# A change to a kernel

A Trainium2 kernel in raw Bass. Each change is traced through the code before it is run; then its result is given, and at the end why.

## The inputs

From the reference program:

~~~python
kernel_name = 'mk_adaln_ffn_d1_seqx_r4_a2b83c'
_drawn_inputs = setup_inputs
def setup_inputs(seed: int=0):
    np.random.seed(seed)
    _w = jnp.asarray
    def _rec_inputs():
        import jax
        import jax.numpy as jnp
        _rk = jax.random.key(seed)
        x = -7.109e-05 + 0.9999 * jax.random.normal(jax.random.fold_in(_rk, 1), (32, 64, 512), jnp.float32)
        _lenS = 64 - jax.random.randint(jax.random.fold_in(_rk, 7), (32,), 0, max(1, 64 // 4) + 1, jnp.int32)
        _lenS2 = 64 - jax.random.randint(jax.random.fold_in(_rk, 8), (32,), 0, max(1, 64 // 4) + 1, jnp.int32)
        itok_B_1_198 = jax.random.randint(jax.random.fold_in(_rk, 11), (32,), 1, 199, jnp.int32)
        return (x, itok_B_1_198)
    x, itok_B_1_198 = _rec_inputs()
    def _L0_cond_setup():
        import jax, jax.numpy as jnp
        import numpy as np
        B, C, T = (128, 64, 512)
        S, D = (200, 64)
        key = jax.random.key(seed)
        k1, k2, k3 = jax.random.split(key, 3)
        x = jax.random.normal(k1, (B, C, T), dtype=jnp.float32)
        conditions = jax.random.randint(k2, (B,), 0, S, dtype=jnp.int64)
        weights = jax.random.normal(k3, (S, C, D), dtype=jnp.float32) / jnp.sqrt(jnp.float32(C))
        return {'x': x, 'conditions': conditions, 'weights': weights}
    _L0_cond_all = _L0_cond_setup()
    _L0_cond_in = {k: v for k, v in _L0_cond_all.items() if k in ('weights',)}
    del _L0_cond_all
    def _L0_ffn_setup():
        import jax, jax.numpy as jnp
        import numpy as np
        E = 8
        CAPACITY_FACTOR = 1.25
        B, T, H, I = (4, 256, 512, 352)
        key = jax.random.key(seed)
        k0, k1, k2, k3, k4 = jax.random.split(key, 5)
        x = jax.random.normal(k0, (B, T, H), jnp.float32)
        Wr = jax.random.normal(k1, (E, H), jnp.float32) * 0.02
        Wg = jax.random.normal(k2, (E, I, H), jnp.float32) * 0.02
        Wu = jax.random.normal(k3, (E, I, H), jnp.float32) * 0.02
        Wd = jax.random.normal(k4, (E, H, I), jnp.float32) * 0.02
        return {'x': x, 'Wr': Wr, 'Wg': Wg, 'Wu': Wu, 'Wd': Wd}
    _L0_ffn_all = _L0_ffn_setup()
    _L0_ffn_in = {k: v for k, v in _L0_ffn_all.items() if k in ('Wr', 'Wg', 'Wu', 'Wd')}
    del _L0_ffn_all
    return {'x': x, 'itok_B_1_198': itok_B_1_198, 'L0_cond_weights': _L0_cond_in['weights'], 'L0_ffn_Wr': _L0_ffn_in['Wr'], 'L0_ffn_Wg': _L0_ffn_in['Wg'], 'L0_ffn_Wu': _L0_ffn_in['Wu'], 'L0_ffn_Wd': _L0_ffn_in['Wd']}
def setup_inputs(seed=0):
    import zlib
    import numpy as np
    out = dict(_drawn_inputs(seed))
    spreads = {}
    factors = {'L0_cond_weights': 4.589,
     'L0_ffn_Wr': 5.386,
     'L0_ffn_Wg': 4.656,
     'L0_ffn_Wu': 4.544,
     'L0_ffn_Wd': 4.542}
    for name, (base, spread) in spreads.items():
        noise = np.random.default_rng([zlib.crc32(name.encode()), seed]).standard_normal(out[name].shape)
        drawn = base * np.exp(spread * noise) if base else spread * noise
        out[name] = jnp.asarray(drawn.astype(out[name].dtype))
    for name, factor in factors.items():
        out[name] = (out[name] * factor).astype(out[name].dtype)
    return out
~~~

## The kernel

This version passes the check below. Parts that the changes do not touch are left out, as marked.

~~~python
from contextlib import ExitStack
import concourse.bass as bass
from concourse import mybir
B, C, D, H = 32, 64, 64, 512
N = B * D
S = 200
E, I = 8, 352
TOP = 2
CAP = int(1.25 * (N * TOP / E))
P = 128
TT = N // P
KH = H // P
KI = (I + P - 1) // P
IP = KI * P
IR = I - (KI - 1) * P
TPE = CAP // P
NT = E * TPE
A = TOP * TT
Q = 32
PLACED = B // 2
CQ = P // PLACED
CP = C // CQ
FAR = 100000
UNIT = [(k * 2 * I, (k + 1) * 2 * I) for k in range(KH)] + [(KH * 2 * I, KH * 2 * I + KI * H)]
NU = len(UNIT)
DOWN = UNIT[-1][0]
WC = UNIT[-1][1]
XR = 4
NM = TT // 2
HALF = TT // 2
AQ = 8
BEFORE_RANKS = 4
W0_EARLY = 1
LG = ((0, 3), (3, 5), (5, 7), (7, NM))
GATED = 2 * LG[1][1]
EARLY_PAIRS = 2
WARM_UP = 10
KEEP_WARM = 18
BASE = TPE - 1
WIDE = BASE * P
PART = I - 2 * P
MIX = P - PART
REST = PART - MIX
F32 = mybir.dt.float32
F32R = mybir.dt.float32r
BF16 = mybir.dt.bfloat16
F16 = mybir.dt.float16
# ... lines 48 to 50 left out
ALU = mybir.AluOpType
ACT = mybir.ActivationFunctionType
AX = mybir.AxisListType.X
def build(nc, x, cond, wcond, wr, wgu, wd, out):
    xf_dram = nc.dram_tensor("xf_dram", (N, H), F32, kind="Internal").ap()
    gates_dram = nc.dram_tensor("gates_dram", (N, E), F32, kind="Internal").ap()
    ctx = ExitStack()
    with ctx:
        def sb(name, shape, dt=F32):
            return ctx.enter_context(nc.sbuf_tensor(name, shape, dt))
        def pb(name):
            return ctx.enter_context(nc.psum_tensor(name, [P, 512], F32))
        def pb2(name):
            return ctx.enter_context(nc.psum_tensor(name, [P, 2, 512], F32))
        def sem(name):
            return ctx.enter_context(nc.semaphore(name))
        ident = sb("ident", [P, P])
# ... lines 68 to 71 left out
        iota_q = sb("iota_q", [P, P, AQ], F16)
# ... lines 73 to 111 left out
        xhi = sb("xhi", [P, 3, H], F32R)
        xlo = sb("xlo", [P, 3, H], F32R)
# ... lines 114 to 121 left out
        with nc.sbuf_tensor("x_sb", [P, TT, H], F32) as x_sb,                 nc.sbuf_tensor("xf_sb", [P, TT, H], F32) as xf_sb:
# ... lines 123 to 128 left out
        h4_last = sb("h4_last", [P, WIDE])
        w_rest = sb("w_rest", [P, 2, KH, 2, REST], F32R)
        xg = sb("xg", [P, TPE, H])
# ... lines 132 to 142 left out
        ps_hT, ps_xT, ps_y = bank[7], bank[2], bank[0:2]
        consts = sem("consts")
        CONSTS = 17
        IDENT = 3
        RANKS = 12
# ... lines 148 to 164 left out
        lg_ps = sem("lg_ps")
        top_ok = sem("top_ok")
        sub_ok = sem("sub_ok")
        gates_ok = sem("gates_ok")
        ex_ok = sem("ex_ok")
        route = sem("route")
        xf_ps = sem("xf_ps")
        xf_ok = sem("xf_ok")
        xf_out = sem("xf_out")
        gates_out = sem("gates_out")
        oh_ok = sem("oh_ok")
        rank_ps = sem("rank_ps")
        more_ok = sem("more_ok")
        slot_ok = sem("slot_ok")
        what_ok = sem("what_ok")
        pick_ok = sem("pick_ok")
        oh_clear = sem("oh_clear")
        slot_ps = sem("slot_ps")
        lists_ok = sem("lists_ok")
# ... lines 184 to 189 left out
        xg_in = [sem(f"xg_in{t}") for t in range(TPE)]
        xT_ps = sem("xT_ps")
        xhi_ok = sem("xhi_ok")
        xlo_ok = sem("xlo_ok")
        gu_ps = sem("gu_ps")
        silu_warm = sem("silu_warm")
        silu_ok = sem("silu_ok")
        h_ok = sem("h_ok")
        hT_ps = sem("hT_ps")
        hhi_ok = sem("hhi_ok")
        hlo_ok = sem("hlo_ok")
        y_ps = sem("y_ps")
        rest_clear = sem("rest_clear")
        rest_copy = sem("rest_copy")
        rest_ok = sem("rest_ok")
        acc_ps = sem("acc_ps")
        silu4_ok = sem("silu4_ok")
        prod_ok = sem("prod_ok")
        hhi4_ok = sem("hhi4_ok")
        hlo4_ok = sem("hlo4_ok")
        down_ps = sem("down_ps")
        y_ok = sem("y_ok")
        y_out = [sem(f"y_out{t}") for t in range(TPE)]
        block = ctx.enter_context(nc.Block())
        x_t = x.rearrange("(j p) h -> p j h", p=P)
        xf_t = xf_dram.rearrange("(j p) h -> p j h", p=P)
        TURN_DVE = [1, 2, 5, 6, 9]
        TURN_ACT = [j for j in range(TT) if j not in TURN_DVE]
        def group_of(j):
            return [g for g, (a, b) in enumerate(LG) if a * 2 <= j < b * 2][0]
        def lg_view(a, b):
            banks, first = (ps_lg, 0) if b <= LG[2][1] * 2 else (ps_last, LG[3][0] * 2)
            return (banks[:, :, (a - first) // 2 * E:(b - first) // 2 * E]
                    .rearrange("p o (j e) -> p j o e", e=E))
        def lg_of(j):
            return lg_view(j // 2 * 2, j // 2 * 2 + 2)[:, 0, j % 2, :]
        def gate_up_banks(s):
            return bank[3:5] if s == 1 else bank[5:7]
        def x_buffer(s):
            return 2 if s == TPE - 1 else s % 2
        def passed_over(eng, e, full, short):
            more_there = eng.value_load(more[0:1, e:e + 1])
            with eng.If(more_there > 0):
                full()
            with eng.Else():
                short()
        def turn_bank(e, t):
            return bank[(2, 5, 6, 2)[t]] if e == 1 else (ps_xT, ps_hT)[t % 2]
        MIXED, REMAINDER, GATE_0, UP_0, GATE_1, UP_1 = range(6)
        ACC_BANK = (bank[3], bank[4], bank[5], bank[6], bank[3], bank[4])
        ACCS, SILUS, PRODS, HALVES, DOWNS = 7, 5, 4, 4, 6
        @block.sync
        def _(sp):
            def load_x(m):
                js = slice(m * 2, m * 2 + 2)
                sp.dma_start(x_sb[:, js, :], x_t[:, js, :]).then_inc(x_in[m], 16)
            sp.dma_start(condb[:, :], cond[:, :]).then_inc(cond_in, 16)
            load_x(0)
            load_x(1)
            sp.dma_start(wr_sb[:, :, :], wr[:, :, :]).then_inc(wr_in, 16)
            for m in range(2, NM):
                load_x(m)
            def place(j):
                sp.dma_start(wq[:, j, :], wsel_sb[(j - HALF) * 2 * CQ:(j - HALF + 1) * 2 * CQ, :]
                             .rearrange("q (c d) -> q c d", d=D)).then_inc(placed[group_of(j) - 1], 16)
            sp.wait_ge(wsel_in, 16)
            for j in range(HALF, TT):
                place(j)
            def load_unit(e, u):
                a, b = UNIT[u]
                if u < KH:
                    sp.dma_start(raw[:, a:b], wgu[bass.ds(e, 1), u * P:(u + 1) * P, :]
                                 .rearrange("o p i -> (o p) i")).then_inc(raw_in[u], 16)
                else:
                    full = (KI - 1) * P
                    sp.dma_start(raw[:, a:a + (KI - 1) * H].rearrange("p (c h) -> p c h", c=KI - 1),
                                 wd[bass.ds(e, 1), 0:full, :]
                                 .rearrange("o (c p) h -> p (o c) h", p=P)).then_inc(raw_in[u], 16)
                    sp.dma_start(raw[0:IR, a + (KI - 1) * H:b], wd[bass.ds(e, 1), full:I, :]
                                 .rearrange("o p h -> (o p) h")).then_inc(raw_in[u], 16)
            sp.wait_ge(pad_ok, 1)
            for u in range(KH):
                load_unit(0, u)
            for m in range(NM - 1):
                sp.wait_ge(xf_ok, m * 2 + 2)
                sp.dma_start(xf_t[:, m * 2:m * 2 + 2, :],
                             xf_sb[:, m * 2:m * 2 + 2, :]).then_inc(xf_out, 16)
            for j in range(TT - 2, TT):
                sp.wait_ge(xf_ok, j + 1)
                sp.dma_start(xf_t[:, j:j + 1, :], xf_sb[:, j:j + 1, :]).then_inc(xf_out, 16)
            sp.wait_ge(gates_ok, 2)
            sp.dma_start(gates_dram.rearrange("(j p) e -> p j e", p=P),
                         gate[:, :, :]).then_inc(gates_out, 16)
            load_unit(0, KH)
            sp.wait_ge(xg_in[0], 16)
            for u in range(NU):
                sp.wait_ge(wlo0_ok, u + 1)
                load_unit(1, u)
            for t in range(TPE):
                sp.wait_ge(xg_in[t], 16)
            for q in range(TT // XR):
                rows = slice(q * XR * P, (q + 1) * XR * P)
                sp.dma_start(out[rows, :], x[rows, :]).then_inc(out_init, 16)
            sp.dma_start(out[N:N + CAP, :], x[0:CAP, :]).then_inc(out_init, 16)
            with sp.Fori(2, E) as e:
                for u in range(NU):
                    sp.wait_ge(wlo_ok, (e - 2) * NU + u + 1)
                    load_unit(e, u)
            for t in range(TPE):
                sp.wait_ge(y_out[t], 16 * E)
        @block.gpsimd
        def _(pool):
            nc.gpsimd.iota(row_i[:, :], [[0, 1]], base=0,
                           channel_multiplier=1).then_inc(consts, 1)
            nc.gpsimd.memset(ident[:, :], 0.0).then_inc(consts, 1)
            pool.wait_ge(consts, 2)
            nc.gpsimd.affine_select(out=ident[:, :], in_=ident[:, :], compare_op=ALU.not_equal,
                                    fill=1.0, base=0, pattern=[[-1, P]],
                                    channel_multiplier=1).then_inc(consts, 1)
            pool.wait_ge(cidx_ok, 2)
            nc.gpsimd.indirect_dma_start(
                out=wsel_sb[:, :], out_offset=None,
# ... lines 312 to 314 left out
            for j in range(HALF):
# ... lines 316 to 318 left out
                ).then_inc(row_in[group_of(j)], 16)
            nc.gpsimd.memset(ones[:, :], 1.0).then_inc(consts, 1)
            nc.gpsimd.memset(upper[:, :], 1.0).then_inc(consts, 1)
            pool.wait_ge(consts, IDENT + 2)
            nc.gpsimd.affine_select(out=upper[:, :], in_=upper[:, :], compare_op=ALU.is_ge,
                                    fill=0.0, base=0, pattern=[[1, P]],
                                    channel_multiplier=-1).then_inc(consts, 1)
            nc.gpsimd.iota(iota_e[:, :], [[1, E]], base=0, channel_multiplier=0,
                           allow_small_or_imprecise_dtypes=True).then_inc(consts, 1)
            nc.gpsimd.memset(carry[:, :, :], 1.0).then_inc(consts, 1)
            pool.wait_ge(consts, IDENT + 5)
            nc.gpsimd.tensor_copy(upper_odd[:, :], upper[:, :]).then_inc(consts, 1)
            nc.gpsimd.memset(carry[:, :, 0:1], 0.0).then_inc(consts, 1)
            pool.wait_ge(consts, IDENT + 7)
            nc.gpsimd.memset(upper_odd[0:C, C:P], 0.0).then_inc(consts, 1)
            pool.wait_ge(consts, RANKS - 1)
            nc.gpsimd.memset(upper_odd[C:P, 0:C], 1.0).then_inc(consts, 1)
            pool.wait_ge(consts, RANKS)
            for t, pattern, base, step in (
                    (iota_t[:, :, :], [[1, NT], [0, A]], 0, 0),
                    (number[:, :, :], [[0, NT], [0, TOP], [P, TT]], 1, 1),
                    (iota_q[:, :, :], [[1, P], [0, AQ]], 0, 0),
                    (spare[:, :], [[0, E], [P, TPE]], N, 1)):
                nc.gpsimd.iota(t, pattern, base=base, channel_multiplier=step,
                               allow_small_or_imprecise_dtypes=True).then_inc(consts, 1)
            nc.gpsimd.memset(h_sb[:, I:IP], 0.0).then_inc(consts, 1)
            pool.wait_ge(lists_ok, 1)
            pool.wait_ge(xf_out, 16 * (TT // 2 + 1))
            def gather(n):
                if n >= TPE:
                    pool.wait_ge(xT_ps, n - TPE + 1)
                    if n % TPE == BASE:
                        pool.wait_ge(xg_in[BASE], 16 * (n // TPE))
                nc.gpsimd.indirect_dma_start(
                    out=xg[:, n % TPE, :], out_offset=None, in_=xf_dram[:, :],
                    in_offset=bass.IndirectOffsetOnAxis(ap=src_row[:, n:n + 1], axis=0),
                ).then_inc(xg_in[n % TPE], 16)
            def gather_gates(n):
                if n >= TPE:
                    pool.wait_ge(y_ok, n - TPE + 1)
                    if n % TPE == BASE:
                        pool.wait_ge(gate_in[BASE], 16 * (n // TPE))
                nc.gpsimd.indirect_dma_start(
                    out=gate_g[:, n % TPE, :], out_offset=None, in_=gates_dram[:, :],
                    in_offset=bass.IndirectOffsetOnAxis(ap=src_row[:, n:n + 1], axis=0),
                ).then_inc(gate_in[n % TPE], 16)
            def scatter(n):
                if n % TPE == 0 and n > 0:
                    for q in range(TPE):
                        pool.wait_ge(y_out[q], 16 * (n // TPE))
                pool.wait_ge(y_ok, n + 1)
                nc.gpsimd.indirect_dma_start(
                    out=out[:, :], in_=y_sb[:, n % TPE, :], in_offset=None,
                    out_offset=bass.IndirectOffsetOnAxis(ap=dst_row[:, n:n + 1], axis=0),
                    compute_op=ALU.add,
                ).then_inc(y_out[n % TPE], 16)
            for n in range(TPE):
                gather(n)
            nc.gpsimd.memset(h4_last[PART:P, :], 0.0).then_inc(rest_clear, 1)
            pool.wait_ge(gates_out, 16)
            for n in range(TPE):
                gather_gates(n)
            pool.wait_ge(lists_ok, 2)
            for n in range(TPE, 2 * TPE - 1):
                gather(n)
            pool.wait_ge(out_init, 16 * (TT // XR + 1))
            for n in range(NT):
                if n + 2 * TPE - 1 < NT:
# ... lines 387 to 391 left out
        def _(act):
            def xf_copy(n, s):
                act.wait_ge(xf_ps, n + 1)
                nc.scalar.activation(xf_sb[:, bass.ds(n, 1), 0:H], ps_xf[s][:, :].unsqueeze(1),
                                     ACT.Copy).then_inc(xf_ok, 1)
            for j in TURN_ACT:
                act.wait_ge(tT_ps, j + 1)
                if j >= XR:
                    act.wait_ge(xrT_ps, j // 2 - 1)
                nc.scalar.activation(turned_sb[:, j % XR, :, :],
                                     ps_tT[j % XR][:, :].rearrange("p (k c) -> p k c", k=KH),
                                     ACT.Copy).then_inc(tT_act_ok, 1)
            def w_high(u, half, e):
                a, b = UNIT[u]
                act.wait_ge(raw_in[u], (e + 1) * (16 if u < KH else 32))
                last = nc.scalar.activation(w[:, half, 0, a:b], raw[:, a:b], ACT.Copy)
                if e > 0 and u < KH:
                    last = nc.scalar.activation(w_rest[:, half, u, 0, :],
                                                raw[:, a + 3 * P:a + 3 * P + REST],
                                                ACT.Copy)
                last.then_inc(whi_ok, 1)
            def exps(h):
                act.wait_ge(sub_ok, (1, 3)[h])
                js = (slice(0, GATED), slice(GATED, TT))[h]
                nc.scalar.activation(ex[:, js, :], lg[:, js, :], ACT.Exp).then_inc(ex_ok, 1)
# ... lines 417 to 428 left out
            with act.Fori(2, TT // XR) as i:
                for s in range(XR):
                    xf_copy(i * XR + s, s)
            for u in range(W0_EARLY, KH):
                w_high(u, 0, 0)
            def x_high(s):
                act.wait_ge(xT_ps, s + 1)
                nc.scalar.activation(xhi[:, x_buffer(s), :], ps_xT[:, :],
                                     ACT.Copy).then_inc(xhi_ok, 1)
            def base_x_high(e, t, n):
                act.wait_ge(xT_ps, e * TPE + t + 1)
                nc.scalar.activation(xhi4[:, :, t * P:(t + 1) * P],
                                     turn_bank(e, t)[:, :].rearrange("p (k c) -> p k c", k=KH),
                                     ACT.Copy).then_inc(xhi_ok, n)
            def fifth_x_high(e):
                act.wait_ge(xT_ps, e * TPE + TPE)
                nc.scalar.activation(xhi[:, 2, :], ps_xT[:, :], ACT.Copy).then_inc(xhi_ok, 1)
            def y_scale(e, t, n, ps_ok, count):
                act.wait_ge(ps_ok, count)
                act.wait_ge(y_out[t], e * 16)
                act.wait_ge(gate_in[t], (e + 1) * 16)
                nc.scalar.activation(y_sb[:, t, :], ps_y[(e * TPE + t) % 2][:, :], ACT.Copy,
                                     scale=gate_g[:, t, e:e + 1]).then_inc(y_ok, n)
            def first_expert(s, n):
                is_last = s + n == TPE
                if is_last:
                    base_x_high(1, 0, n)
                else:
                    x_high(s + 1)
                act.wait_ge(gu_ps, s + 1)
                nc.scalar.activation(g_sb[:, 0:I], gate_up_banks(s)[0][:, 0:I],
                                     ACT.Silu).then_inc(silu_ok, n)
                for t in range(s, s + n):
                    if t >= 1:
                        w_high(t - 1, 1, 1)
                act.wait_ge(hT_ps, s + 1)
                nc.scalar.activation(hhi[:, x_buffer(s), :], ps_hT[:, 0:IP],
                                     ACT.Copy).then_inc(hhi_ok, n)
                if s > 0:
                    y_scale(0, s - 1, 1, y_ps, s)
                if is_last:
                    for t in range(1, BASE):
                        base_x_high(1, t, 1)
                    y_scale(0, s, n, y_ps, s + 1)
            def h_high(c, n):
                source = h4_last if c == KI - 1 else h4
                nc.scalar.activation(hhi4[:, c, :], source[:, :], ACT.Copy).then_inc(hhi4_ok, n)
            def expert(e):
                half = e % 2
                acc, silu, prod, down = [each * (e - 1) for each in (ACCS, SILUS, PRODS, DOWNS)]
                def next_w_high(u):
                    if e + 1 < E:
                        w_high(u, 1 - half, e + 1)
# ... lines 482 to 503 left out
                def rest(n):
                    act.wait_ge(acc_ps, acc + GATE_1 + 1)
                    nc.scalar.activation(g_sb[:, :], ACC_BANK[GATE_1][:, :],
                                         ACT.Silu).then_inc(silu4_ok, n)
                    if n == 1:
                        fifth_x_high(e)
                    next_w_high(3)
                    act.wait_ge(prod_ok, prod + 3)
                    h_high(1, n)
                    if n == 1:
                        act.wait_ge(acc_ps, acc + ACCS)
                        nc.scalar.activation(g_sb[:, 0:I], ACC_BANK[GATE_0][:, 0:I],
                                             ACT.Silu).then_inc(silu4_ok, 1)
                    if e + 1 < E:
                        base_x_high(e + 1, 0, n)
                        base_x_high(e + 1, 1, 1)
                    y_scale(e, 0, 1, down_ps, down + 1)
                    if e + 1 < E:
                        base_x_high(e + 1, 2, 1)
                    y_scale(e, 1, 1, down_ps, down + 2)
                    if e + 1 < E:
                        base_x_high(e + 1, 3, 1)
                    y_scale(e, 2, 1, down_ps, down + 3)
                    if n == 1:
                        act.wait_ge(down_ps, down + 4)
                        nc.scalar.activation(hhi[:, 2, :], ps_hT[:, 0:IP],
                                             ACT.Copy).then_inc(hhi4_ok, 1)
                        y_scale(e, 3, 1, down_ps, down + 5)
                        y_scale(e, 4, 1, down_ps, down + 6)
                    else:
                        y_scale(e, 3, 2, down_ps, down + 4)
                passed_over(act, e, lambda: rest(1), lambda: rest(2))
            act.wait_ge(consts, IDENT)
            nc.scalar.activation(g_sb[:, 0:1], ident[:, 0:1], ACT.Silu).then_inc(silu_warm, 1)
            x_high(0)
            w_high(KH, 0, 0)
            act.wait_ge(silu_warm, 1)
            act.wait_ge(more_ok, 1)
            for s in range(BASE - 1):
                first_expert(s, 1)
            def with_fifth():
                first_expert(BASE - 1, 1)
                first_expert(BASE, 1)
            passed_over(act, 0, with_fifth, lambda: first_expert(BASE - 1, 2))
# ... lines 548 to 550 left out
        def _(dve):
# ... lines 552 to 568 left out
            def link(ins):
                chain[0] += 1
                ins.then_inc(route, 1)
                dve.wait_ge(route, chain[0])
            def turn_copy(j):
                dve.wait_ge(tT_ps, j + 1)
                if j >= XR:
                    dve.wait_ge(xrT_ps, j // 2 - 1)
                nc.vector.tensor_copy(
                    turned_sb[:, j % XR, :, :],
                    ps_tT[j % XR][:, :].rearrange("p (k c) -> p k c", k=KH)).then_inc(tT_dve_ok, 1)
            def xrT_copy(m):
                dve.wait_ge(xrT_ps, m + 1)
                nc.vector.tensor_copy(xrT[:, m % 2, :], ps_xrT[:, 0:2 * P]).then_inc(xrT_ok, 1)
            def xr_sum(m):
                dve.wait_ge(xr_ps, m + 1)
                parts = ps_xr[:, 0:2 * P].rearrange("p (j k c) -> p j c k", j=2, k=KH)
                nc.vector.reduce_sum(xr[:, m * 2:m * 2 + 2, :], parts[:, :, 0:E, :],
                                     AX).then_inc(xr_ok, 1)
            def top_two(g):
                dve.wait_ge(lg_ps, g + 1)
                tiles_of = range(LG[g][0] * 2, LG[g][1] * 2)
                for j in tiles_of:
                    last = nc.vector.max(v8[:, j, :], lg_of(j))
                link(last)
                for j in tiles_of:
                    last = nc.vector.max_index(i8[:, j, :], v8[:, j, :], lg_of(j))
                last.then_inc(top_ok, 1)
                dve.wait_ge(top_ok, g + 1)
            top = i8[:, :, 0:TOP].rearrange("p j c -> p c j")
            def one_hot(h):
                js = slice(h * HALF, (h + 1) * HALF)
                wide = [P, E, TOP, HALF]
                nc.vector.tensor_tensor(
                    oh.rearrange("p e (c j) -> p e c j", c=TOP)[:, :, :, js],
                    iota_e[:, :].unsqueeze(2).unsqueeze(3).broadcast_to(wide),
                    top[:, :, js].unsqueeze(1).broadcast_to(wide),
                    ALU.is_equal).then_inc(oh_ok, 1)
# ... lines 607 to 616 left out
            def subtract(a, b):
                nc.vector.tensor_tensor(lg[:, a:b, :].rearrange("p (j o) e -> p j o e", o=2),
                                        lg_view(a, b),
                                        v8[:, a:b, 0:1].rearrange("p (j o) e -> p j o e", o=2)
                                        .broadcast_to([P, (b - a) // 2, 2, E]),
                                        ALU.subtract).then_inc(sub_ok, 1)
            def gates(h):
                a, b = ((0, GATED), (GATED, TT))[h]
                dve.wait_ge(ex_ok, h + 1)
                link(nc.vector.reduce_sum(sm[:, a:b], ex[:, a:b, :], AX))
                link(nc.vector.reciprocal(sm[:, a:b], sm[:, a:b]))
                nc.vector.tensor_tensor(gate[:, a:b, :], ex[:, a:b, :],
                                        sm[:, a:b].unsqueeze(2).broadcast_to([P, b - a, E]),
                                        ALU.mult).then_inc(gates_ok, 1)
# ... lines 631 to 647 left out
            def flat(t):
                return t[:, :, :].rearrange("p e a -> p (e a)")
# ... lines 650 to 681 left out
            def w0_low(u):
                a, b = UNIT[u]
                dve.wait_ge(whi_ok, u + 1)
                nc.vector.tensor_tensor(w[:, 0, 1, a:b], raw[:, a:b], w[:, 0, 0, a:b].bitcast(F32),
                                        ALU.subtract).then_inc(wlo0_ok, 1)
            for u in range(W0_EARLY):
                w0_low(u)
# ... lines 689 to 698 left out
            nc.vector.tensor_tensor(dst_row[:, :], token[:, :], empty[:, :],
                                    ALU.add).then_inc(lists_ok, 1)
            for u in range(W0_EARLY, KH):
                w0_low(u)
            def x_low(s):
                b = x_buffer(s)
                dve.wait_ge(xhi_ok, s + 1)
                nc.vector.tensor_tensor(xlo[:, b, :], ps_xT[:, :], xhi[:, b, :].bitcast(F32),
                                        ALU.subtract).then_inc(xlo_ok, 1)
            def base_x_low(e, t, n):
                dve.wait_ge(xhi_ok, e * TPE + t + 1)
                cols = slice(t * P, (t + 1) * P)
                nc.vector.tensor_tensor(xlo4[:, :, cols],
                                        turn_bank(e, t)[:, :].rearrange("p (k c) -> p k c", k=KH),
                                        xhi4[:, :, cols].bitcast(F32),
                                        ALU.subtract).then_inc(xlo_ok, n)
            def fifth_x_low(e):
                dve.wait_ge(xhi_ok, e * TPE + TPE)
                nc.vector.tensor_tensor(xlo[:, 2, :], ps_xT[:, :], xhi[:, 2, :].bitcast(F32),
                                        ALU.subtract).then_inc(xlo_ok, 1)
            def w_low(u, e):
                a, b = UNIT[u]
                half = e % 2
                dve.wait_ge(whi_ok, e * NU + u + 1)
                last = nc.vector.tensor_tensor(w[:, half, 1, a:b], raw[:, a:b],
                                               w[:, half, 0, a:b].bitcast(F32), ALU.subtract)
                if u < KH:
                    last = nc.vector.tensor_tensor(w_rest[:, half, u, 1, :],
                                                   raw[:, a + 3 * P:a + 3 * P + REST],
                                                   w_rest[:, half, u, 0, :].bitcast(F32),
                                                   ALU.subtract)
                last.then_inc(wlo_ok, 1)
            def token_product(ps_up):
                nc.vector.tensor_tensor(h_sb[:, 0:2 * P], g_sb[:, PART:I], ps_up[:, 0:2 * P],
                                        ALU.mult)
                return nc.vector.tensor_tensor(h_sb[:, 2 * P:I], g_sb[:, 0:PART],
                                               ps_up[:, 2 * P:I], ALU.mult)
            def first_expert(s, n):
                is_last = s + n == TPE
                if is_last:
                    base_x_low(1, 0, n)
                else:
                    x_low(s + 1)
                dve.wait_ge(silu_ok, s + 1)
                token_product(gate_up_banks(s)[1]).then_inc(h_ok, n)
                for t in range(s, s + n):
                    if t >= 1:
                        w_low(t - 1, 1)
                dve.wait_ge(hhi_ok, s + 1)
                b = x_buffer(s)
                nc.vector.tensor_tensor(hlo[:, b, :], ps_hT[:, 0:IP], hhi[:, b, :].bitcast(F32),
                                        ALU.subtract).then_inc(hlo_ok, n)
                if is_last:
                    for t in range(1, BASE):
                        base_x_low(1, t, 1)
            def expert(e):
                acc, silu, high = [each * (e - 1) for each in (ACCS, SILUS, HALVES)]
                def next_w_low(u):
                    if e + 1 < E:
                        w_low(u, e + 1)
                def h_low(c, n):
                    source = h4_last if c == KI - 1 else h4
                    nc.vector.tensor_tensor(hlo4[:, c, :], source[:, :],
                                            hhi4[:, c, :].bitcast(F32),
                                            ALU.subtract).then_inc(hlo4_ok, n)
# ... lines 764 to 769 left out
                nc.vector.tensor_tensor(h4_last[0:PART, :], g_sb[0:PART, :],
                                        ACC_BANK[MIXED][0:PART, :], ALU.mult).then_inc(prod_ok, 1)
                dve.wait_ge(hhi4_ok, high + 1)
                h_low(KI - 1, 1)
                next_w_low(1)
                dve.wait_ge(silu4_ok, silu + 3)
                dve.wait_ge(acc_ps, acc + UP_0 + 1)
                nc.vector.tensor_tensor(h4[:, :], g_sb[:, :], ACC_BANK[UP_0][:, :],
                                        ALU.mult).then_inc(prod_ok, 1)
                dve.wait_ge(hhi4_ok, high + 2)
                h_low(0, 1)
                next_w_low(2)
                def rest(n):
                    if n == 1:
                        fifth_x_low(e)
                    next_w_low(3)
                    dve.wait_ge(hlo4_ok, high + 2)
                    dve.wait_ge(silu4_ok, silu + 4)
                    dve.wait_ge(acc_ps, acc + UP_1 + 1)
                    nc.vector.tensor_tensor(h4[:, :], g_sb[:, :], ACC_BANK[UP_1][:, :],
                                            ALU.mult).then_inc(prod_ok, n)
                    dve.wait_ge(hhi4_ok, high + 3)
                    h_low(1, n)
                    if n == 1:
                        dve.wait_ge(silu4_ok, silu + SILUS)
                        token_product(ACC_BANK[UP_0]).then_inc(prod_ok, 1)
                    if e + 1 < E:
                        base_x_low(e + 1, 0, n)
                        for t in range(1, BASE):
                            base_x_low(e + 1, t, 1)
                    if n == 1:
                        dve.wait_ge(hhi4_ok, high + HALVES)
                        nc.vector.tensor_tensor(hlo[:, 2, :], ps_hT[:, 0:IP],
                                                hhi[:, 2, :].bitcast(F32),
                                                ALU.subtract).then_inc(hlo4_ok, 1)
                passed_over(dve, e, lambda: rest(1), lambda: rest(2))
            x_low(0)
            w0_low(KH)
            dve.wait_ge(more_ok, 1)
            for s in range(BASE - 1):
                first_expert(s, 1)
            def with_fifth():
                first_expert(BASE - 1, 1)
                first_expert(BASE, 1)
            passed_over(dve, 0, with_fifth, lambda: first_expert(BASE - 1, 2))
            for e in range(1, E):
                expert(e)
        @block.tensor
        def _(pe):
            def turned(j):
                if j in TURN_ACT:
                    pe.wait_ge(tT_act_ok, TURN_ACT.index(j) + 1)
                else:
                    pe.wait_ge(tT_dve_ok, TURN_DVE.index(j) + 1)
            def x_tile_turn(j):
                pe.wait_ge(x_in[j // 2], 16)
                if j >= XR:
                    turned(j - XR)
                for k in range(KH):
                    last = nc.tensor.transpose(ps_tT[j % XR][:, k * P:(k + 1) * P],
                                               x_sb[:, j, k * P:(k + 1) * P], ident[:, :])
                last.then_inc(tT_ps, 1)
            def router(m):
                for j in (m * 2, m * 2 + 1):
                    turned(j)
                if m >= 1:
                    pe.wait_ge(xrT_ok, m)
                r = m * 2 % XR
                for k in range(KH):
                    last = nc.tensor.matmul(ps_xrT[k * Q:(k + 1) * Q, 0:2 * P]
                                            .rearrange("q (j c) -> q j c", j=2), wr_sb[:, k, :],
                                            turned_sb[:, r:r + 2, k, :], start=True, stop=True)
                last.then_inc(xrT_ps, 1)
            def turn(m):
                pe.wait_ge(xrT_ok, m + 1)
                if m >= 1:
                    pe.wait_ge(xr_ok, m)
                for j in range(2):
                    last = nc.tensor.transpose(ps_xr[:, j * P:(j + 1) * P],
                                               xrT[:, m % 2, j * P:(j + 1) * P], ident[:, :])
                last.then_inc(xr_ps, 1)
            def quadrants(j):
                low, high = slice(0, C), slice(C, P)
                return ((low, low), (high, high)) if j % 2 == 0 else ((low, high), (high, low))
# ... lines 854 to 868 left out
            def condition(j):
                if j >= XR:
                    pe.wait_ge(xf_ok, j - XR + 2)
                for q in (0, 1):
                    for n in (j, j + 1):
                        rows, cols = quadrants(n)[q]
                        last = nc.tensor.matmul(ps_xf[n % XR][cols, :], wq[rows, n, :],
                                                x_sb[rows, n, :], start=True, stop=True)
                last.then_inc(xf_ps, 2)
# ... lines 878 to 913 left out
                condition(j)
            pe.wait_ge(consts, CONSTS)
            pe.wait_ge(what_ok, 1)
            for a in range(A):
                if a % AQ == 0:
                    pe.wait_ge(pick_ok, a // AQ + 1)
                last = nc.tensor.matmul(ps_slot, pick_p[:, a // AQ, :, a % AQ], pick_t[:, :, a],
                                        start=(a == 0), stop=(a == A - 1))
            last.then_inc(slot_ps, 1)
            for _ in range(KEEP_WARM):
                nc.tensor.matmul(ps_hT[:, :], iota_q[:, 0:P // AQ, :]
                                 .rearrange("p q a -> p (q a)"),
                                 iota_q[:, 0:H // AQ, :].rearrange("p q a -> p (q a)"),
                                 start=True, stop=True)
            pe.wait_ge(xf_ok, TT)
            def x_turn(e, t, n, ps):
                pe.wait_ge(xg_in[t], (e + 1) * 16)
                for k in range(KH):
                    last = nc.tensor.transpose(ps[:, k * P:(k + 1) * P],
                                               xg[:, t, k * P:(k + 1) * P], ident[:, :])
                last.then_inc(xT_ps, n)
            def token_gate_up(ps_gate, ps_up, half, b, ks):
                for left, parts in ((xhi, (0, 1)), (xlo, (0,))):
                    if left is xlo and 0 in ks:
                        yield
                    for k in ks:
                        u = UNIT[k][0]
                        c = slice(k * P, (k + 1) * P)
                        for part in parts:
                            for ps, o in ((ps_gate, u + I), (ps_up, u)):
                                last = nc.tensor.matmul(
                                    ps[:, 0:I], left[:, b, c], w[:, half, part, o:o + I],
                                    start=(k == 0 and left is xhi and part == 0),
                                    stop=(k == KH - 1 and left is xlo))
                yield last
            def first_gate_up(s, n, ks):
                if 0 in ks:
                    pe.wait_ge(xhi_ok, s + 1)
                ps_gate, ps_up = gate_up_banks(s)
                steps = token_gate_up(ps_gate, ps_up, 0, x_buffer(s), ks)
                if 0 in ks:
                    next(steps)
                    pe.wait_ge(xlo_ok, s + 1)
                last = next(steps)
                if KH - 1 in ks:
                    last.then_inc(gu_ps, n)
            def down(ps, half, left_high, left_low, cs, closes):
                for c in cs:
                    o = DOWN + c * H
                    for q, (left, part) in enumerate(((left_high, 0), (left_high, 1),
                                                      (left_low, 0))):
                        last = nc.tensor.matmul(ps[:, :], left(c), w[:, half, part, o:o + H],
                                                start=(c == 0 and q == 0),
                                                stop=(closes and c == cs[-1] and q == 2))
                return last
            def token_down(ps, half, b, cs):
                def of(t):
                    return lambda c: t[:, b, c * P:(c + 1) * P]
                return down(ps, half, of(hhi), of(hlo), cs, KI - 1 in cs)
            def first_down(s, n, cs):
                if 0 in cs:
                    pe.wait_ge(hlo_ok, s + 1)
                    if s == 0:
                        pe.wait_ge(wlo0_ok, NU)
                    if s > 1:
                        pe.wait_ge(y_ok, s - 1)
                last = token_down(ps_y[s % 2], 0, x_buffer(s), cs)
                if KI - 1 in cs:
                    last.then_inc(y_ps, n)
            def turn_h():
                for c in range(KI):
                    last = nc.tensor.transpose(ps_hT[:, c * P:(c + 1) * P],
                                               h_sb[:, c * P:(c + 1) * P], ident[:, :])
                return last
            def first_turn_h(s, n):
                pe.wait_ge(h_ok, s + 1)
                turn_h().then_inc(hT_ps, n)
            def first_x_turn(s):
                if s > 0:
                    pe.wait_ge(xlo_ok, s)
                x_turn(0, s, 1, ps_xT)
            def first_expert(s, n):
                is_last = s + n == TPE
                if s == 0:
                    pe.wait_ge(wlo0_ok, KH)
                if s != 1:
                    first_gate_up(s, n, (0, 1))
                if is_last:
                    pe.wait_ge(xlo_ok, s + 1)
                    x_turn(1, 0, n, turn_bank(1, 0))
                else:
                    first_x_turn(s + 1)
                first_gate_up(s, n, (2, 3))
                if s == 0:
                    first_gate_up(1, 1, (0, 1))
                    first_turn_h(0, 1)
                else:
                    first_down(s - 1, 1, (0, 1))
                    first_turn_h(s, n)
                    first_down(s - 1, 1, (2,))
                if is_last:
                    x_turn(1, 1, 1, turn_bank(1, 1))
                    x_turn(1, 2, 1, turn_bank(1, 2))
                    pe.wait_ge(xlo_ok, TPE + 1)
                    x_turn(1, 3, 1, turn_bank(1, 3))
                    first_down(s, n, (0, 1, 2))
            def expert(e):
# ... lines 1021 to 1024 left out
                def columns(what, k, part):
                    o = UNIT[k][0] + first_column[what]
                    return w[:, half, part, o:o + P]
                def accumulate(what, n):
                    for k in range(KH):
                        for part in (0, 1):
                            nc.tensor.matmul(ACC_BANK[what][:, :], columns(what, k, part),
                                             xhi4[:, k, :], start=(k == 0 and part == 0),
                                             stop=False)
                    if what == MIXED:
                        pe.wait_ge(xlo_ok, e * TPE + BASE)
                    for k in range(KH):
                        last = nc.tensor.matmul(ACC_BANK[what][:, :], columns(what, k, 0),
                                                xlo4[:, k, :], start=False, stop=(k == KH - 1))
                    last.then_inc(acc_ps, n)
                def accumulate_remainder():
                    def together(k):
                        return nc.tensor.matmul(ACC_BANK[REMAINDER][:, :],
                                                w_rest[:, half, k, :, :]
                                                .rearrange("p l c -> p (l c)"),
                                                xhi4[:, k, :], start=(k == 0), stop=(k == KH - 1))
                    for k in range(KH - 1):
                        together(k)
                    for k in range(KH):
                        nc.tensor.matmul(ACC_BANK[REMAINDER][0:REST, :], w_rest[:, half, k, 0, :],
                                         xlo4[:, k, :], start=False, stop=False)
                    together(KH - 1).then_inc(acc_ps, 1)
                def base_down(t, n):
                    def of(part):
                        return lambda c: part[:, c, t * P:(t + 1) * P]
# ... lines 1055 to 1071 left out
                def rest(n):
                    if n == 1:
                        x_turn(e, BASE, 1, ps_xT)
                    pe.wait_ge(rest_ok, e)
                    accumulate(UP_1, n)
                    if n == 1:
                        pe.wait_ge(prod_ok, prod + 2)
                        pe.wait_ge(xhi_ok, e * TPE + TPE)
                        steps = token_gate_up(ACC_BANK[GATE_0], ACC_BANK[UP_0], half, 2, range(KH))
                        next(steps)
                        pe.wait_ge(xlo_ok, e * TPE + TPE)
                        next(steps).then_inc(acc_ps, 1)
                    if e + 1 < E:
                        x_turn(e + 1, 0, n, turn_bank(e + 1, 0))
                        x_turn(e + 1, 1, 1, turn_bank(e + 1, 1))
                    base_down(0, 1)
                    if e + 1 < E:
                        pe.wait_ge(xlo_ok, (e + 1) * TPE + 1)
                        x_turn(e + 1, 2, 1, turn_bank(e + 1, 2))
                    base_down(1, 1)
                    if e + 1 < E:
                        pe.wait_ge(xlo_ok, (e + 1) * TPE + 2)
                        x_turn(e + 1, 3, 1, turn_bank(e + 1, 3))
                    base_down(2, 1)
                    if n == 1:
                        pe.wait_ge(prod_ok, prod + PRODS)
                        if e + 1 < E:
                            pe.wait_ge(xlo_ok, (e + 1) * TPE + BASE)
                        turn_h().then_inc(down_ps, 1)
                    base_down(3, 1 if n == 1 else 3)
                    if n == 1:
                        pe.wait_ge(hlo4_ok, high + HALVES)
                        pe.wait_ge(y_ok, e * TPE + BASE - 1)
                        token_down(ps_y[(e * TPE + BASE) % 2], half, 2,
                                   (0, 1, 2)).then_inc(down_ps, 1)
                passed_over(pe, e, lambda: rest(1), lambda: rest(2))
            pe.wait_ge(more_ok, 1)
            first_x_turn(0)
            for s in range(BASE - 1):
                first_expert(s, 1)
            def with_fifth():
                first_expert(BASE - 1, 1)
                first_expert(BASE, 1)
            passed_over(pe, 0, with_fifth, lambda: first_expert(BASE - 1, 2))
            for e in range(1, E):
                expert(e)
def kernel(x, itok_B_1_198, L0_cond_weights, L0_ffn_Wr, L0_ffn_Wg, L0_ffn_Wu, L0_ffn_Wd):
# ... lines 1119 to 1135 left out
    ins = [nc.dram_tensor(name, a.shape, mybir.dt.from_np(a.dtype), kind="ExternalInput").ap()
           for name, a in arrays.items()]
    out = nc.dram_tensor("out", (N + CAP, H), F32, kind="ExternalOutput").ap()
# ... lines 1139 to 1142 left out
~~~

## The check

Each version is built for the chip and then run in the instruction-level simulator with its race detector on. The run must end, and the outputs must be finite and agree with the reference within bounds. A version can fail by a data race, a semaphore race, a deadlock, NaN or inf, wrong values, a read of memory that it has not written, or a refusal by the build. The simulator fills memory that was never written with NaN and refuses most reads of bytes that still belong to an earlier tile.

## Change 1, to the kernel above

~~~diff
--- before.py
+++ after.py
@@ -35,7 +35,8 @@
 GATED = 2 * LG[1][1]
 EARLY_PAIRS = 2
 WARM_UP = 10
-KEEP_WARM = 18
+KEEP_WARM = (6, 5)
+KW = 16
 BASE = TPE - 1
 WIDE = BASE * P
 PART = I - 2 * P
@@ -171,6 +172,7 @@
         xf_ps = sem("xf_ps")
         xf_ok = sem("xf_ok")
         xf_out = sem("xf_out")
+        xf_last_out = sem("xf_last_out")
         gates_out = sem("gates_out")
         oh_ok = sem("oh_ok")
         rank_ps = sem("rank_ps")
@@ -200,6 +202,10 @@
         hlo_ok = sem("hlo_ok")
         y_ps = sem("y_ps")
         rest_clear = sem("rest_clear")
+        xT_half = sem("xT_half")
+        xhi_half = sem("xhi_half")
+        xlo_half = sem("xlo_half")
+        first_sent = sem("first_sent")
         rest_copy = sem("rest_copy")
         rest_ok = sem("rest_ok")
         acc_ps = sem("acc_ps")
@@ -276,7 +282,8 @@
                              xf_sb[:, m * 2:m * 2 + 2, :]).then_inc(xf_out, 16)
             for j in range(TT - 2, TT):
                 sp.wait_ge(xf_ok, j + 1)
-                sp.dma_start(xf_t[:, j:j + 1, :], xf_sb[:, j:j + 1, :]).then_inc(xf_out, 16)
+                sp.dma_start(xf_t[:, j:j + 1, :], xf_sb[:, j:j + 1, :]).then_inc(
+                    xf_out if j < TT - 1 else xf_last_out, 16)
             sp.wait_ge(gates_ok, 2)
             sp.dma_start(gates_dram.rearrange("(j p) e -> p j e", p=P),
                          gate[:, :, :]).then_inc(gates_out, 16)
@@ -343,7 +350,8 @@
                                allow_small_or_imprecise_dtypes=True).then_inc(consts, 1)
             nc.gpsimd.memset(h_sb[:, I:IP], 0.0).then_inc(consts, 1)
             pool.wait_ge(lists_ok, 1)
-            pool.wait_ge(xf_out, 16 * (TT // 2 + 1))
+            pool.wait_ge(xf_out, 16 * (TT // 2))
+            pool.wait_ge(xf_last_out, 16)
             def gather(n):
                 if n >= TPE:
                     pool.wait_ge(xT_ps, n - TPE + 1)
@@ -372,9 +380,11 @@
                     out_offset=bass.IndirectOffsetOnAxis(ap=dst_row[:, n:n + 1], axis=0),
                     compute_op=ALU.add,
                 ).then_inc(y_out[n % TPE], 16)
-            for n in range(TPE):
+            gather(0)
+            nc.gpsimd.memset(h4_last[PART:P, 0:KW], 0.0).then_inc(first_sent, 1)
+            for n in range(1, TPE):
                 gather(n)
-            nc.gpsimd.memset(h4_last[PART:P, :], 0.0).then_inc(rest_clear, 1)
+            nc.gpsimd.memset(h4_last[PART:P, KW:], 0.0).then_inc(rest_clear, 1)
             pool.wait_ge(gates_out, 16)
             for n in range(TPE):
                 gather_gates(n)
@@ -435,6 +445,11 @@
                 act.wait_ge(xT_ps, s + 1)
                 nc.scalar.activation(xhi[:, x_buffer(s), :], ps_xT[:, :],
                                      ACT.Copy).then_inc(xhi_ok, 1)
+            def first_x_high_halves():
+                for ps, cols, turned, done in ((ps_xT, slice(0, H // 2), xT_half, xhi_half),
+                                               (ps_hT, slice(H // 2, H), xT_ps, xhi_ok)):
+                    act.wait_ge(turned, 1)
+                    nc.scalar.activation(xhi[:, 0, cols], ps[:, cols], ACT.Copy).then_inc(done, 1)
             def base_x_high(e, t, n):
                 act.wait_ge(xT_ps, e * TPE + t + 1)
                 nc.scalar.activation(xhi4[:, :, t * P:(t + 1) * P],
@@ -535,7 +550,7 @@
                 passed_over(act, e, lambda: rest(1), lambda: rest(2))
             act.wait_ge(consts, IDENT)
             nc.scalar.activation(g_sb[:, 0:1], ident[:, 0:1], ACT.Silu).then_inc(silu_warm, 1)
-            x_high(0)
+            first_x_high_halves()
             w_high(KH, 0, 0)
             act.wait_ge(silu_warm, 1)
             act.wait_ge(more_ok, 1)
@@ -705,6 +720,13 @@
                 dve.wait_ge(xhi_ok, s + 1)
                 nc.vector.tensor_tensor(xlo[:, b, :], ps_xT[:, :], xhi[:, b, :].bitcast(F32),
                                         ALU.subtract).then_inc(xlo_ok, 1)
+            def first_x_low_halves():
+                for ps, cols, high, done in ((ps_xT, slice(0, H // 2), xhi_half, xlo_half),
+                                             (ps_hT, slice(H // 2, H), xhi_ok, xlo_ok)):
+                    dve.wait_ge(high, 1)
+                    nc.vector.tensor_tensor(xlo[:, 0, cols], ps[:, cols],
+                                            xhi[:, 0, cols].bitcast(F32),
+                                            ALU.subtract).then_inc(done, 1)
             def base_x_low(e, t, n):
                 dve.wait_ge(xhi_ok, e * TPE + t + 1)
                 cols = slice(t * P, (t + 1) * P)
@@ -803,7 +825,7 @@
                                                 hhi[:, 2, :].bitcast(F32),
                                                 ALU.subtract).then_inc(hlo4_ok, 1)
                 passed_over(dve, e, lambda: rest(1), lambda: rest(2))
-            x_low(0)
+            first_x_low_halves()
             w0_low(KH)
             dve.wait_ge(more_ok, 1)
             for s in range(BASE - 1):
@@ -920,11 +942,16 @@
                 last = nc.tensor.matmul(ps_slot, pick_p[:, a // AQ, :, a % AQ], pick_t[:, :, a],
                                         start=(a == 0), stop=(a == A - 1))
             last.then_inc(slot_ps, 1)
-            for _ in range(KEEP_WARM):
-                nc.tensor.matmul(ps_hT[:, :], iota_q[:, 0:P // AQ, :]
-                                 .rearrange("p q a -> p (q a)"),
-                                 iota_q[:, 0:H // AQ, :].rearrange("p q a -> p (q a)"),
-                                 start=True, stop=True)
+            def keep_warm(count):
+                for _ in range(count):
+                    nc.tensor.matmul(ps_hT[:, :], iota_q[:, 0:P // AQ, :]
+                                     .rearrange("p q a -> p (q a)"),
+                                     iota_q[:, 0:H // AQ, :].rearrange("p q a -> p (q a)"),
+                                     start=True, stop=True)
+            pe.wait_ge(xf_out, 16 * (TT // 2))
+            keep_warm(KEEP_WARM[0])
+            pe.wait_ge(first_sent, 1)
+            keep_warm(KEEP_WARM[1])
             pe.wait_ge(xf_ok, TT)
             def x_turn(e, t, n, ps):
                 pe.wait_ge(xg_in[t], (e + 1) * 16)
@@ -932,6 +959,13 @@
                     last = nc.tensor.transpose(ps[:, k * P:(k + 1) * P],
                                                xg[:, t, k * P:(k + 1) * P], ident[:, :])
                 last.then_inc(xT_ps, n)
+            def first_x_turn_halves():
+                pe.wait_ge(xg_in[0], 16)
+                for ps, ks, done in ((ps_xT, (0, 1), xT_half), (ps_hT, (2, 3), xT_ps)):
+                    for k in ks:
+                        last = nc.tensor.transpose(ps[:, k * P:(k + 1) * P],
+                                                   xg[:, 0, k * P:(k + 1) * P], ident[:, :])
+                    last.then_inc(done, 1)
             def token_gate_up(ps_gate, ps_up, half, b, ks):
                 for left, parts in ((xhi, (0, 1)), (xlo, (0,))):
                     if left is xlo and 0 in ks:
@@ -948,12 +982,12 @@
                 yield last
             def first_gate_up(s, n, ks):
                 if 0 in ks:
-                    pe.wait_ge(xhi_ok, s + 1)
+                    pe.wait_ge(xhi_ok if s > 0 else xhi_half, s + 1)
                 ps_gate, ps_up = gate_up_banks(s)
                 steps = token_gate_up(ps_gate, ps_up, 0, x_buffer(s), ks)
                 if 0 in ks:
                     next(steps)
-                    pe.wait_ge(xlo_ok, s + 1)
+                    pe.wait_ge(xlo_ok if s > 0 else xlo_half, s + 1)
                 last = next(steps)
                 if KH - 1 in ks:
                     last.then_inc(gu_ps, n)
@@ -1106,7 +1140,7 @@
                                    (0, 1, 2)).then_inc(down_ps, 1)
                 passed_over(pe, e, lambda: rest(1), lambda: rest(2))
             pe.wait_ge(more_ok, 1)
-            first_x_turn(0)
+            first_x_turn_halves()
             for s in range(BASE - 1):
                 first_expert(s, 1)
             def with_fifth():
~~~

### Trace

1. The diff, in order.
- Constants: `KEEP_WARM = (6, 5)` replaces 18, and `KW = 16` is new.
- Semaphores: `xf_last_out`, `xT_half`, `xhi_half`, `xlo_half` and `first_sent` are added.
- SP: the last `xf_dram` store moves from `xf_out` to `xf_last_out`.
- Pool: the wait is split in two. The `h4_last` memset is split at column 16, and its first part moves between `gather(0)` and `gather(1)` with `first_sent`.
- ACT: `first_x_high_halves` replaces `x_high(0)`, reading bank 2 and bank 7.
- DVE: `first_x_low_halves` replaces `x_low(0)`.
- PE: keep-warm runs as 6 then 5 matmuls behind two waits. `first_x_turn_halves` replaces `first_x_turn(0)`. `first_gate_up(0, …)` waits on the half semaphores.

2. `xf_out` counts. N = 2048, so TT = 16 and NM = 8. The loop `for m in range(NM - 1)` gives 7 stores and j = 14 gives one more, so `xf_out` ends at 8·16 = 128. The j = 15 store goes to `xf_last_out`, ending at 16. Both pool and PE wait for `16 * (TT // 2)` = 128, the full total. Could a late store's early engine increments satisfy a wait meant for an earlier store? The Trainium skill warns of this on the DMA page where in-flight DMAs share a semaphore, but 128 needs every increment of all eight. Keeping 128 with nine stores on one semaphore would have been ambiguous; the split removes the ninth. The 128 and 16 waits together cover what 144 covered.

3. Can PE's new waits close a cycle? `pe.wait_ge(xf_out, 128)` needs `xf_ok` up to 15, which needs ACT copies of `condition` results. Those matmuls are issued before the slot matmuls, ahead of this wait. SP's earlier waits are `wsel_in`, `pad_ok` and `xf_ok`; none of the printed ones depends on PE work placed after keep-warm. `pe.wait_ge(first_sent, 1)` needs pool past `lists_ok` 1, then 128 and 16, then `gather(0)` and a memset. `lists_ok` follows DVE's use of `ps_slot`, whose last matmul increments `slot_ps` before the new waits. Pool's `gather(0)` has n < TPE and so does not wait on `xT_ps`. No cycle is found.

4. Memset split. CAP = 640, TPE = 5, BASE = 4, WIDE = 512, PART = 96. The two writes cover partitions 96–127, columns 0–15 and 16–511: disjoint, together the old region. Only the second raises `rest_clear`. Does a reader behind `rest_clear` also have the first part? The line that consumes `rest_clear` is left out. The first part carries its own `first_sent`, on which PE waits before the transposes; `xT_half` then orders ACT behind it, and `xhi_half` orders DVE. The printed readers of `h4_last` are `h_high` on ACT and `h_low` on DVE, both in experts from 1 on. Both are therefore ordered after both parts if `rest_clear` is waited for as it was.

5. Memory sharing for `h4_last`. It is allocated after the `with` on `x_sb` and `xf_sb`, so it may reuse their bytes. Is the earlier memset too early? It still stands after the 128 and 16 waits, by which time all stores out of `xf_sb` have landed. The sixteenth store itself needs `xf_ok` 16, behind the matmuls that read `x_sb`. The memset still follows every printed last reader of those two tensors.

6. Transposes. `first_x_turn_halves` waits for `xg_in[0]` 16, writes k = 0, 1 to `ps_xT` columns 0–255 (bank 2) with `xT_half`, then k = 2, 3 to `ps_hT` columns 256–511 (bank 7) with `xT_ps` +1. ACT reads `ps[:, cols]` with slices 0:256 and 256:512, matching. Bank 7 was last written by keep-warm on PE, and the skill's tensor-engine page states that matmuls complete in program order; a transpose is such a matmul. Is `xT_ps` = 1 enough for `gather(5)` to overwrite `xg` slot 0? It marks the last of the four transposes, so yes.

7. Bank sharing. While PE writes bank 7, ACT may read bank 2: different banks. While ACT reads bank 7, DVE may read bank 2, which ACT has finished since DVE waits `xhi_half`. DVE reads bank 7 only after `xhi_ok`, when ACT's read is over. PE meanwhile goes to `gate_up_banks(0)` = banks 5 and 6. The next write of bank 2 is `x_turn(0, 1, 1, ps_xT)`, after `xlo_ok` ≥ 1; PE has also met `xlo_half` by then. The next write of bank 7 is `first_turn_h(0, 1)`, later still, behind `h_ok`. No two accesses meet.

8. The gate and up matmuls of tile 0. For ks = (0, 1) PE waits `xhi_half` and then `xlo_half`; the slices read are columns 0–255 of `xhi[:, 0]` and `xlo[:, 0]`, exactly the first halves. For ks = (2, 3) the function has no wait at all, so what guards columns 256–511? Between the two calls stands `first_x_turn(1)`, since s = 0 is not last, with `pe.wait_ge(xlo_ok, s)` at 1. `xlo_ok` 1 is raised by DVE's second half, which itself waited for `xhi_ok` 1. Both high and low second halves are therefore written before k = 2 is read.

9. Later counts. `xT_ps`, `xhi_ok` and `xlo_ok` each still gain exactly 1 for tile 0, so `x_high(1)` waiting 2, `x_low(1)` waiting 2 and `first_gate_up(1, …)` waiting `xhi_ok` 2 keep their meaning. The half semaphores rise once and are waited at 1.

10. Keep-warm operands. They are the same f16 slices of `iota_q`, a tensor held by the outer context for the whole kernel and written before `consts` 17. Running them later changes no reader: bank 7 was already open to them from `slot_ps` on. Operand kinds are legal: ACT and DVE read PSUM in fp32, pool writes only SBUF, and no two-PSUM-input vector instruction appears.

11. Weighing. The riskiest access is the k = 2, 3 read of `xhi` and `xlo` with its direct wait gone; `pe.wait_ge(xlo_ok, s)` in `first_x_turn(1)` closes it. The unseen consumer of `rest_clear` is the remaining small doubt. The forecast is that the version passes.

Verdict before the run: it passes the check (chance of passing: 91 in 100).

### Result

The version passed the check.

## Why change 1 passed

A near version failed with a semaphore race:

~~~text
SemaphoreRace: PE (I-2707) waits for semaphore $137 xf_out >= 128, which can be met by SP (I-77) (incremented it to 16), SP (I-79) (incremented it to 32), SP (I-81) (incremented it to 48), SP (I-83) (incremented it to 64), SP (I-85) (incremented it to 80), SP (I-87) (incremented it to 96), SP (I-89) (incremented it to 112), SP (I-91) (incremented it to 128) and also by SP (I-79) (incremented it to 32), SP (I-81) (incremented it to 48), SP (I-83) (incremented it to 64), SP (I-85) (incremented it to 80), SP (I-87) (incremented it to 96), SP (I-89) (incremented it to 112), SP (I-91) (incremented it to 128), SP (I-93) (incremented it to 144): on hardware the wait may pass after either.
~~~

From that version to this one:

~~~diff
--- before.py
+++ after.py
@@ -38,5 +38,4 @@
 KEEP_WARM = (6, 5)
 KW = 16
-STORES_FIRST = 8
 BASE = TPE - 1
 WIDE = BASE * P
@@ -174,4 +173,5 @@
         xf_ok = sem("xf_ok")
         xf_out = sem("xf_out")
+        xf_last_out = sem("xf_last_out")
         gates_out = sem("gates_out")
         oh_ok = sem("oh_ok")
@@ -283,5 +283,6 @@
             for j in range(TT - 2, TT):
                 sp.wait_ge(xf_ok, j + 1)
-                sp.dma_start(xf_t[:, j:j + 1, :], xf_sb[:, j:j + 1, :]).then_inc(xf_out, 16)
+                sp.dma_start(xf_t[:, j:j + 1, :], xf_sb[:, j:j + 1, :]).then_inc(
+                    xf_out if j < TT - 1 else xf_last_out, 16)
             sp.wait_ge(gates_ok, 2)
             sp.dma_start(gates_dram.rearrange("(j p) e -> p j e", p=P),
@@ -350,5 +351,6 @@
             nc.gpsimd.memset(h_sb[:, I:IP], 0.0).then_inc(consts, 1)
             pool.wait_ge(lists_ok, 1)
-            pool.wait_ge(xf_out, 16 * (TT // 2 + 1))
+            pool.wait_ge(xf_out, 16 * (TT // 2))
+            pool.wait_ge(xf_last_out, 16)
             def gather(n):
                 if n >= TPE:
@@ -947,5 +949,5 @@
                                      iota_q[:, 0:H // AQ, :].rearrange("p q a -> p (q a)"),
                                      start=True, stop=True)
-            pe.wait_ge(xf_out, 16 * STORES_FIRST)
+            pe.wait_ge(xf_out, 16 * (TT // 2))
             keep_warm(KEEP_WARM[0])
             pe.wait_ge(first_sent, 1)
~~~

The place most likely to break was the new early wait on `xf_out` before `keep_warm(KEEP_WARM[0])`. There are eight stores on `xf_out`: seven pairs from `range(NM - 1)` plus the single tile 14, 8·16 = 128. The line `xf_out if j < TT - 1 else xf_last_out` sends tile 15 elsewhere, so 128 is the full total and only all eight stores together can meet it.

In the near version the ninth store also raised `xf_out`, to 144, and PE waited for 128. The message lists both sets: I-77 to I-91, or I-79 to I-93, the second without I-77. That PE wait had the same value, since `16 * STORES_FIRST` is 128; what differs is the ninth increment. The rule in the message is that a wait must not be reachable with an increment that it did not count and that is ordered neither after the wait nor after the increments that it counted; the ninth store's increment is ordered after neither. The Trainium skill's DMA page agrees: DMAs in flight on one semaphore can fill each other's counts.

Before the change, the only printed wait on `xf_out` was Pool's, at the total 144, which is safe. Pool now needs 128 and `xf_last_out` 16, so the gathers still follow all nine stores. In the near version only warm-up matmuls on `iota_q` followed directly behind the wait, and Pool's gathers kept 144, so harm on a chip was unlikely; not run.

The unguarded k = 2, 3 reads of tile 0 are held by `pe.wait_ge(xlo_ok, s)` in `first_x_turn(1)`.

The trace in hindsight. The forecast was right. Step 2 decided it: it counted 7 + 1 stores, found 128 to be the whole total, and named the ninth store on the same semaphore as the ambiguity, which is what the near version's message reports. Step 8 closed the other real risk by finding the `xlo_ok` 1 wait between the two gate and up calls. Step 5's "sixteenth store" is a miscount, since the store that needs `xf_ok` 16 is the ninth, that of tile 15. Step 4 rested on the left-out consumer of `rest_clear`, and step 3 on left-out DVE lines between `slot_ps` and `lists_ok`. The pass settles both doubts for the simulator's check, and nothing about the chip.

To carry over. When a change adds an earlier wait on a semaphore that several DMAs raise, check that the waited value is the total of all increments that can be in flight by then, leaving out those ordered after the counted ones. If a later DMA also raises it and is ordered neither after the wait nor after the increments that the wait counts, raise the waited value to the total that includes that DMA, order that DMA after the wait or the counted increments, or give it its own semaphore; with its own semaphore, every older wait on the total must be changed to match, as Pool's wait was split here.
